# A change to a kernel

A Trainium2 kernel in raw Bass. Each change is traced through the code before it is run; then its result is given, and at the end why.

## The inputs

The reference program's inputs, by name, type and shape:

~~~text
x: float32 [8, 256, 512]
ctx_2048: float32 [8, 256, 512]
L0_xattn_Wi: float32 [1536, 16]
L0_xattn_bi: float32 [16]
L0_xattn_Wf: float32 [1536, 16]
L0_xattn_bf: float32 [16]
L0_xattn_ln_scale: float32 [512]
L0_ffn_w_gate: float32 [2048, 512]
L0_ffn_w_up: float32 [2048, 512]
L0_ffn_w_down: float32 [512, 2048]
~~~

## The kernel

This version passes the check below. Parts that the changes do not touch are left out, as marked.

~~~python
import concourse.bass as bass
from concourse import mybir
from contextlib import ExitStack
F32 = mybir.dt.float32
BF16 = mybir.dt.bfloat16
I32 = mybir.dt.int32
FP8 = mybir.dt.float8e4
ALU = mybir.AluOpType
ACT = mybir.ActivationFunctionType
AX = mybir.AxisListType
P = 128
B, S, E = 8, 256, 512
NH, DH = 16, 32
HC = E // P
HPC = P // DH
NCH = S // P
# ... lines 17 to 19 left out
MXB = 32
VW = DH + 1
SPLIT = 3
DROW = 32
GK = 2 * NH
UN = 1024
# ... lines 26 to 29 left out
NEG = -1e30
D_MAX = 1e18
EXPO = 0x7F800000
W_UNIT = 2.0 ** -4
INV_W = float(252 << 23)
W_SLOPE = 2.0 ** 22 * 0.8125
W_BASE = 2.0 ** 23 * 0.5625 * W_UNIT
W_LOW = -6.0 * W_UNIT
W_HIGH = (2.0 ** 23 * 2.1875 + 6.0) * W_UNIT
INV_A = float((254 - 4) << 23)
ACT_MAX = 7.5 * 2.0 ** -6
W_OUT = 1.0 / (4.0 * W_UNIT)
A_OUT = 16.0
PW = 1024
# ... lines 44 to 50 stand in the diff
    def at(self, step, k):
        return step * self.per + k + 1
    def two_back(self, step, k):
        first = isinstance(step, int) and step == 0
        return self.at(step, max(k - 1, 0) if first else k - 1)
    def unit(self, w):
        return self.at(w, 1)
    def unit_before(self, w, n):
        return self.at(0, 0) if isinstance(w, int) and w < n else self.at(w, 1 - n)
class Chain:
    def __init__(self, eng, sem, per):
        self.eng, self.sem, self.per = eng, sem, per
        self.base = self.k = self.before = 0
    def link(self, ins):
        self.tag(ins)
        self.wait()
# ... lines 67 to 69 left out
    def wait(self):
        self.eng.wait_ge(self.sem, self.base + self.k)
    def enter(self, rounds):
        if self.k:
            self.before, self.k = self.k, 0
        self.base = rounds * self.per + self.before
    def again(self):
        assert self.k == self.per, self.k
        self.k = 0
    def leave(self, rounds):
        self.base, self.k = self.before + rounds * self.per, 0
def kernel_body(nc, x, ctx_in, wi, bi, wf, bf, ln_scale, w_gate, w_up, w_down,
# ... lines 82 to 91 left out
    with ExitStack() as st:
        def sb(name, shape, dt=F32):
            return st.enter_context(nc.sbuf_tensor(name, shape, dt))
        def sem(name):
            return st.enter_context(nc.semaphore(name))
        def stage(name, per=1):
            stages.append(Stage(sem(name), per))
            return stages[-1]
        x1_dram = nc.dram_tensor("x1_scratch", [TILES, P, E], F32, kind="Internal").ap()
        gs_dram = nc.dram_tensor("gate_split_scratch", [2 * SPLIT, P, S], BF16, kind="Internal").ap()
# ... lines 102 to 116 stand in the diff
        qTa = sb("qTa", [P, B, HC, S])
        kTa = sb("kTa", [P, B, HC, S])
# ... lines 119 to 123 left out
        sq = early_part(0).rearrange("p c (h d) -> p c h d", d=DH)
# ... lines 125 to 133 left out
        gT = sb("gT", [P, NCH + 1, P])
        movt = sb("movt", [P, HPC, HC * P], BF16)
# ... lines 136 to 155 stand in the diff
        mv2 = sb("mv2", [P, NCH, 2])
        rs2 = sb("rs2", [P, NCH])
# ... lines 158 to 163 left out
        x8 = sb("x8", [P, NCH * E], FP8)
        xc = sb("xc", [P, NCH * E], BF16)
# ... lines 166 to 172 stand in the diff
        winv = [sb(f"winv{u}", [P, UB]) for u in range(2)]
        pam = sb("pam", [P, PB])
# ... lines 175 to 189 left out
        psA = st.enter_context(nc.psum_tensor("psA", [P, HPC, 512], F32))
        psB = [st.enter_context(nc.psum_tensor(f"psB{i}", [P, 512], F32)) for i in range(2)]
        psC = [st.enter_context(nc.psum_tensor(f"psC{i}", [P, 512], F32)) for i in range(2)]
# ... lines 193 to 202 left out
        dve_ffn_step = sem("dve_ffn_step")
# ... lines 204 to 209 stand in the diff
        mv_ready = stage("mv_ready")
# ... lines 211 to 234 left out
        wT_ev = stage("wT_ev")
# ... lines 236 to 242 left out
        qs_ready = stage("qs_ready")
# ... lines 244 to 249 left out
        h_done = stage("h_done", 8)
        inter_done = stage("inter_done")
# ... lines 252 to 257 stand in the diff
        x1_st = sem("x1_st")
# ... lines 259 to 264 left out
        xqT_ev = stage("xqT_ev")
# ... lines 266 to 282 left out
        def spread(ap, n, width=MXB):
            return ap.unsqueeze(2).broadcast_to([P, n, width])
        def settle(eng):
            eng.sem_inc(waits_carried, 1)
        def pipeline(chain, eng, step):
            step(0, 0, 0, True, False)
            with eng.Fori(0, B // 2 - 1) as i:
                for q in range(2):
                    if chain and q == 0:
                        chain.enter(i)
                    step(2 * i + q + 1, 1 - q, i + q, False, False)
                if chain:
# ... lines 295 to 300 stand in the diff
        @block.sync
        def _(sp):
# ... lines 303 to 317 left out
            for k in range(2):
                sp.dma_start(wgt[:, :, NH * k:NH * (k + 1)], (wi_v, wf_v)[k]).then_inc(const_ld, 16)
# ... lines 320 to 435 left out
        def _(gp):
# ... lines 437 to 439 left out
            nc.gpsimd.affine_select(out=ident[:, :], in_=ident[:, :], compare_op=ALU.not_equal, fill=1.0,
                                    base=0, pattern=[[-1, P]], channel_multiplier=1).then_inc(pool_init, 1)
            gp.wait_ge(pool_init, 2)
            nc.gpsimd.tensor_copy(identb[:, :], ident[:, :]).then_inc(pool_init, 1)
            ch = Chain(gp, pool_pre_step, 2 * POOL_PRE)
# ... lines 445 to 450 left out
            def x_rsqrt(b):
                gp.wait_ge(mv_ready.sem, mv_ready.at(b, 1))
                gp.wait_ge(qn_ready.sem, qn_ready.at(b, 0))
                rsqrt(ch, rs1[:, :], mv[:, :, 1], rt1[:, :], mv[:, :, 0], nm1[:, :],
                      nb1[:, :]).then_inc(rs_ready.sem, 1)
            def scale_w(w, p):
                gp.wait_ge(inv_ready.sem, inv_ready.unit(w))
                gp.wait_ge(wn_ready.sem, wn_ready.unit_before(w, 2))
                settle(gp)
                nc.gpsimd.tensor_tensor(blocks(wy[p][:, :]), blocks(wraw[p][:, :]), spread(winv[p][:, :], UB),
# ... lines 461 to 468 stand in the diff
                    for s in range(SPLIT):
                        if done:
                            gp.wait_ge(hot_step, done)
                        nc.gpsimd.affine_select(out=hot[:, :], in_=hot[:, :], compare_op=ALU.not_equal, fill=1.0,
                                                base=-(DROW * slot + SPLIT + HC * s), pattern=[[-1, HC]],
                                                channel_multiplier=1).then_inc(hot_step, 1)
                        done += 1
                nc.gpsimd.tensor_tensor(cen[:, :], cen[:, :], ident[:, :], ALU.add).then_inc(pool_init, 1)
            def gate_weights():
                gp.wait_ge(const_ld, 16 * 5)
# ... lines 479 to 487 stand in the diff
            pipeline(ch, gp, pre_step)
            scale_w(B, 0)
# ... lines 490 to 499 stand in the diff
                ch.link(nc.gpsimd.tensor_tensor(hn, hn, lns[:, :].unsqueeze(1).broadcast_to([P, NCH, E]), ALU.mult))
# ... lines 501 to 504 left out
                nc.gpsimd.tensor_tensor(x1, hn, xr, ALU.add).then_inc(x1_ready.sem, 1)
# ... lines 506 to 510 left out
            def weigh(b, p):
                gp.wait_ge(gT_ev, 1)
                gp.wait_ge(vp_ready.sem, vp_ready.at(b, 1))
                gp.wait_ge(state_mm.sem, state_mm.at(b, 0))
                settle(gp)
                nc.gpsimd.tensor_tensor(vw[:, :, :].rearrange("p (i j) d -> p i j d", j=HPC),
# ... lines 517 to 547 stand in the diff
                gp.wait_ge(pT_mm.sem, pT_mm.two_back(t, h))
                settle(gp)
                nc.gpsimd.tensor_tensor(blocks(pd[h]), blocks(pc[h]),
                                        spread(ps4[h][:, :], PB), ALU.mult).then_inc(pq_ready.sem, 1)
            def add_x1(t, p, n):
# ... lines 553 to 556 left out
                nc.gpsimd.tensor_tensor(yo[p], x1r[p], ya[p], ALU.add).then_inc(y_out.sem, 1)
# ... lines 558 to 573 left out
        def _(act):
            act.preload_act_table_set("natural_log_exp_and_others")
            def x_norm(b, p):
                act.wait_ge(rs_ready.sem, rs_ready.at(b, 1))
                for c in range(NCH):
                    last = nc.scalar.activation(xt[p][:, c, :], xt[p][:, c, :], ACT.Identity, scale=rs1[:, c:c + 1],
                                                bias=nb1[:, c:c + 1])
                last.then_inc(qn_ready.sem, 1)
            def copy_T(b, k):
                act.wait_ge(tr_done.sem, tr_done.at(b, k + 1))
                for c in range(NCH):
                    last = nc.scalar.activation((qTa, kTa)[k][:, b, :, c * P:(c + 1) * P],
                                                psA[:, 2 * k + c, :].rearrange("p (i t) -> p i t", i=HC), ACT.Copy)
# ... lines 587 to 593 stand in the diff
                nc.scalar.activation((WgT, WuT)[which][:, :, bass.ts(b, 2 * P)],
                                     psC[1][:, :].bitcast(BF16).rearrange("p (c t) -> p c t", c=HC),
                                     ACT.Copy).then_inc(wT_ev.sem, 1)
            def evac_down(w, b):
                act.wait_ge(wT_mm.sem, wT_mm.unit(w))
# ... lines 599 to 608 stand in the diff
            act.wait_ge(dve_init, 1)
            x_norm(0, 0)
# ... lines 611 to 626 left out
            nc.scalar.activation(ab, ab, ACT.Ln, bias=ones[:, 0:1]).then_inc(ls_ready, 1)
            def copy_v(b, p, c):
                act.wait_ge(v_mm.sem, v_mm.at(b, c + 1))
                if c == 0:
                    act.wait_ge(h_done.sem, h_done.at(b - 1, 0) if not isinstance(b, int) or b else h_done.at(0, 0))
                nc.scalar.activation(vp[p][:, c, :, 0:DH], psC[0][:, :].rearrange("p (h d) -> p h d", d=DH),
                                     ACT.Copy).then_inc(vp_ready.sem, 1)
# ... lines 634 to 637 left out
            nc.scalar.activation(e2, nms, ACT.Exp).then_inc(gexp_ready, 1)
            act.wait_ge(split_ready, 1)
            nc.scalar.activation(wj[:, 0:P], ga[:, 0:P], ACT.Exp, bias=ng[:, P - 1:P]).then_inc(gexp_ready, 1)
            act.wait_ge(gexp_ready, 1)
            nc.scalar.activation(g5, ng[:, P:S], ACT.Exp, bias=gmx[:, P - 1:P]).then_inc(g5_ready, 1)
# ... lines 643 to 670 stand in the diff
                for c in range(NCH):
                    last = nc.scalar.activation(xn[:, c, :], x1[:, c, :], ACT.Identity, scale=rs2[:, c:c + 1],
                                                bias=nb2[:, c:c + 1])
                last.then_inc(xn_ready.sem, 1)
            def evac_xq(b):
# ... lines 676 to 713 stand in the diff
                nc.scalar.activation(sg, psA[:, 0:PC, :].rearrange("p a b -> p (a b)"), ACT.Silu,
                                     scale=W_OUT * A_OUT).then_inc(silu_done.sem, 1)
            def pT_copy(t, h):
                act.wait_ge(down_done.sem, down_done.two_back(t, h))
                act.wait_ge(pT_mm.sem, pT_mm.at(t, h + 1))
                nc.scalar.activation(pTs[h], psB[h][:, :].bitcast(BF16), ACT.Copy).then_inc(pT_ev.sem, 1)
            def y_copy(t, p):
                act.wait_ge(down_done.sem, down_done.at(t, 2))
                act.wait_ge(y_out.sem, y_out.at(t, 0))
                nc.scalar.activation(ya[p], psC[p][:, :], ACT.Copy,
                                     scale=(W_OUT * A_OUT) ** 2).then_inc(y_ev.sem, 1)
            def tile(t, p):
                for h in range(2):
# ... lines 727 to 735 stand in the diff
            evac_xq(B - 1)
            with act.Fori(0, TILES // 2 - 1) as i:
# ... lines 738 to 740 left out
                pT_copy(TILES - 1, h)
# ... lines 742 to 750 stand in the diff
            ve.wait_ge(dve_gate_step, 2)
            for j in range(HPC):
# ... lines 753 to 758 left out
            ch = Chain(ve, dve_pre_step, 2 * DVE_PRE)
# ... lines 760 to 765 left out
            def w_front(w, p, n):
                ve.wait_ge(w_ld[p], 16 * n + 16)
                ch.link(reduce_blocks(blocks(wraw[p][:, :]), wam[p][:, :]))
                ch.link(power(wam[p][:, :], ws4[p][:, :]))
# ... lines 770 to 783 stand in the diff
                nc.vector.tensor_tensor(blocks(wq[p][:, :]), blocks(wq[p][:, :]), spread(ws4[p][:, :], UB),
# ... lines 785 to 790 stand in the diff
                ve.wait_ge(st_ready.sem, st_ready.at(b, 1))
                ve.wait_ge(rs_ready.sem, rs_ready.at(b, 0))
                settle(ve)
                for c in range(NCH):
# ... lines 795 to 806 stand in the diff
            pipeline(ch, ve, pre_step)
            ch = Chain(ve, dve_gate_step, 0)
# ... lines 809 to 814 left out
            ve.wait_ge(hot_step, 2 * NCH * SPLIT)
            nc.vector.tensor_copy(movt[:, :, :].rearrange("p j (i t) -> p j i t", t=P),
                                  hot[:, :].unsqueeze(1).unsqueeze(3).broadcast_to([P, HPC, HC, P])).then_inc(tables_ready, 1)
# ... lines 818 to 824 stand in the diff
            ch.link(nc.vector.tensor_scalar(ng, gmx, -1.0, None, ALU.mult))
            nc.vector.tensor_tensor(nms, ng, fc, ALU.subtract).then_inc(decay_ready, 1)
# ... lines 827 to 832 left out
            ch.wait()
# ... lines 834 to 837 left out
            w_pow(B + 1, 1)
# ... lines 839 to 850 stand in the diff
                ch.wait()
# ... lines 852 to 855 left out
                nc.vector.scalar_tensor_tensor(out=sm[:, 0], in0=sm[:, 1], scalar=EPS, in1=sm[:, 1],
                                               op0=ALU.mult, op1=ALU.mult)
# ... lines 858 to 868 stand in the diff
                for c in range(NCH):
# ... lines 870 to 875 left out
            def x1_round(b):
                flat = xn.rearrange("p c e -> p (c e)")
                ve.wait_ge(xn_ready.sem, xn_ready.at(b, 1))
                ch.link(reduce_blocks(blocks(flat), xam[:, :]))
                ve.wait_ge(xq_ready.sem, xq_ready.at(b, 0))
# ... lines 881 to 885 left out
                ve.wait_ge(xqT_mm.sem, xqT_mm.at(b, 0))
                settle(ve)
# ... lines 888 to 926 stand in the diff
                ve.wait_ge(up_done.sem, up_done.at(t, h + 1))
                nc.vector.tensor_tensor(pr, sg, psA[:, PC:2 * PC, :].rearrange("p a b -> p (a b)"),
                                        ALU.mult).then_inc(p_ready.sem, 1)
                ve.wait_ge(p_ready.sem, p_ready.at(t, h + 1))
                fch.link(reduce_blocks(blocks(pr), pam[:, :]))
                ve.wait_ge(pq_ready.sem, pq_ready.two_back(t, h))
                fch.link(power(pam[:, :], ps4[h][:, :]))
                inverse(ps4[h][:, :], pinv[:, :], INV_A).then_inc(s4_ready.sem, 1)
                ve.wait_ge(s4_ready.sem, s4_ready.at(t, h + 1))
# ... lines 936 to 955 left out
        def _(pe):
# ... lines 957 to 992 left out
            def w_transpose(w, p, order):
                pe.wait_ge(wT_ev.sem, wT_ev.unit_before(w, 1))
                pe.wait_ge(wq_ready.sem, wq_ready.unit(w))
                dst = psC[1][:, :].bitcast(BF16)
                for s, d in order:
                    last = nc.tensor.transpose(dst[:, d * P:(d + 1) * P], wq[p][:, s * P:(s + 1) * P], identb[:, :])
                last.then_inc(wT_mm.sem, 1)
            rows_order = [(t * HC + c, c * 2 + t) for c in range(HC) for t in range(2)]
# ... lines 1001 to 1028 left out
            def state(b):
                pe.wait_ge(ctc_ld, 16 * b + 16)
                pe.wait_ge(vp_ready.sem, vp_ready.at(b, 2))
                pe.wait_ge(vw_ready.sem, vw_ready.at(b, 1))
                for h in range(NH):
                    i4, j = divmod(h, HPC)
                    last = nc.tensor.matmul(psC[0][DH * j:DH * (j + 1), i4 * VW:(i4 + 1) * VW],
                                            ctc[:, DH * h:DH * (h + 1)], vw[:, h, :], start=True, stop=True)
                last.then_inc(state_mm.sem, 1)
            def qk(b, c):
                pe.wait_ge(h_ev.sem, h_ev.at(b, c))
                settle(pe)
                for i4 in range(HC):
                    for j in range(HPC):
                        r = slice(DH * j, DH * (j + 1))
                        last = nc.tensor.matmul(psA[:, j, i4 * P:(i4 + 1) * P], kTa[r, b, i4, c * P:(c + 1) * P],
                                                qTa[r, b, i4, c * P:(c + 1) * P], start=True, stop=True)
                        if i4 == HC - 1:
                            last.then_inc(qk_done.sem, 1)
            def decay(b, p, n):
                c, j = divmod(n, HPC)
                if n == 0:
                    pe.wait_ge(d_ld, 16 * NCH * (1 + SPLIT) * b + 16 * NCH * (1 + SPLIT))
# ... lines 1052 to 1058 stand in the diff
            def heads(b, p, n):
                c, j = divmod(n, HPC)
                if j == 0:
# ... lines 1062 to 1077 stand in the diff
                pe.wait_ge(xq_ready.sem, xq_ready.at(b, 1))
                dst = psC[1][:, :].bitcast(BF16)
                for k in range(NCH * HC):
# ... lines 1081 to 1119 stand in the diff
            pe.wait_ge(gexp_ready, 2)
            for k in range(NCH + 1):
                src = e2[:, k * P:(k + 1) * P] if k < NCH else wj[:, 0:P]
# ... lines 1123 to 1134 stand in the diff
                pe.wait_ge(silu_done.sem, silu_done.at(t, h))
                for a in range(PC):
# ... lines 1137 to 1164 left out
            def tile(t, b, q):
                for h in range(2):
                    p_transpose(t - 1, h)
                    gate(t, b, q, h)
                    up(t, b, q, h)
# ... lines 1170 to 1179 stand in the diff
            with pe.Fori(0, TILES // 2 - 1) as i:
                for p in range(2):
# ... lines 1182 to 1205 left out
~~~

## The check

Each version is built for the chip and then run in the instruction-level simulator with its race detector on. The run must end, and the outputs must be finite and agree with the reference within bounds. A version can fail by a data race, a semaphore race, a deadlock, NaN or inf, wrong values, a read of memory that it has not written, or a refusal by the build. The simulator fills memory that was never written with NaN and refuses most reads of bytes that still belong to an earlier tile.

## Change 1, to the kernel above

~~~diff
--- before.py
+++ after.py
@@ -44,7 +44,7 @@
 PC = PW // E
 PK = PW // P
 PB = PW // MXB
-DVE_PRE, DVE_LINKS, FFN_LINKS, POOL_PRE, POOL_LINKS = 3, 15, 6, 2, 3
+DVE_PRE, DVE_LINKS, FFN_LINKS, POOL_PRE, POOL_LINKS = 3, 15, 6, 2, 6
 class Stage:
     def __init__(self, sem, per):
         self.sem, self.per = sem, per
@@ -102,15 +102,13 @@
         g5_dram = nc.dram_tensor("gate_carry_scratch", [P, P], F32, kind="Internal").ap()
         ident = sb("ident", [P, P])
         identb = sb("identb", [P, P], BF16)
-        mask = sb("mask", [P, HC, P], BF16)
+        mask = sb("mask", [P, P], BF16)
         hot = sb("hot", [P, HC], BF16)
-        wgt = sb("wgt", [P, 3 * HC, GK])
         brow = sb("brow", [1, GK])
         cen = sb("cen", [P, P])
         lns = sb("lns", [P, E])
-        mhalf = sb("mhalf", [P, NCH * NH])
+        mhalf = sb("mhalf", [P, NCH])
         wbase = sb("wbase", [P, 1])
-        ones = sb("ones", [P, S])
         WgT = sb("WgT", [P, HC, INNER], BF16)
         WuT = sb("WuT", [P, HC, INNER], BF16)
         WdT = sb("WdT", [P, IC, E], BF16)
@@ -136,20 +134,22 @@
         statt = sb("statt", [P, HPC, P], BF16)
         g5b = sb("g5b", [P, HC, P])
         ctc = sb("ctc", [P, E])
-        qs = sb("qs", [P, HC, P])
-        Sst = sb("Sst", [P, HC, VW])
+        qs = [sb(f"qs{p}", [P, HC, P]) for p in range(2)]
+        Sst = [sb(f"Sst{p}", [P, HC, VW]) for p in range(2)]
         vp = [sb(f"vp{p}", [P, NCH, NH, VW]) for p in range(2)]
         vw = sb("vw", [P, NH, VW])
         Dt = [sb(f"Dt{n}", [P, HC * P]) for n in range(2)]
-        CT = [sb(f"CT{n}", [P, HC * P]) for n in range(2)]
-        hf = sb("hf", [P, NCH, NH, VW])
-        gn = qs[:, :, :].rearrange("p (a c) t -> p a c t", a=2)
+        CT = [sb(f"CT{n}", [P, HC * P]) for n in range(HPC)]
+        hf = [sb(f"hf{p}", [P, NCH, NH, VW]) for p in range(2)]
+        wgt = vw[:, :, :].rearrange("p h d -> p (h d)")[:, 0:3 * HC * GK].rearrange("p (c k) -> p c k", k=GK)
+        ones = qs[0][:, 0:NCH, :].rearrange("p a t -> p (a t)")
+        gn = qs[1][:, :, :].rearrange("p (a c) t -> p a c t", a=2)
         ig, ab = (Dt[0][:, k * S:(k + 1) * S] for k in range(2))
         mn, f2 = (Dt[1][:, k * S:(k + 1) * S] for k in range(2))
         ga, gmx = (CT[0][:, k * S:(k + 1) * S] for k in range(2))
         ng = CT[1][:, 0:S]
         fc, nms, e2, wj, g5 = mn, ab, ig, f2, ab[:, 0:P]
-        spl = hf[:, :, :, :].rearrange("p c h d -> p (c h d)")[:, 0:SPLIT * S].bitcast(BF16) \
+        spl = hf[0][:, :, :, :].rearrange("p c h d -> p (c h d)")[:, 0:SPLIT * S].bitcast(BF16) \
             .rearrange("p (s t) -> p s t", t=S)
         sm = sb("sm", [P, 5, NCH, NH])
         st2 = sb("st2", [P, NCH, 6])
@@ -166,7 +166,7 @@
         xd = xc
         wraw = [sb(f"wraw{u}", [P, UN]) for u in range(2)]
         wy = [sb(f"wy{u}", [P, UN]) for u in range(2)]
-        wm = [sb(f"wm{u}", [P, UN]) for u in range(2)]
+        wm = sb("wm", [P, UN])
         wq = [sb(f"wq{u}", [P, UN], BF16) for u in range(2)]
         wam = [sb(f"wam{u}", [P, UB]) for u in range(2)]
         ws4 = [sb(f"ws4{u}", [P, UB]) for u in range(2)]
@@ -204,6 +204,7 @@
         pool_pre_step = sem("pool_pre_step")
         pool_step = sem("pool_step")
         act_gate_step = sem("act_gate_step")
+        act_step = sem("act_step")
         x_ld = [sem(f"x_ld{p}") for p in range(2)]
         c_ld = [sem(f"c_ld{p}") for p in range(2)]
         st_ready = stage("st_ready")
@@ -252,6 +253,7 @@
         h_ev = stage("h_ev", 2)
         sq_ready = stage("sq_ready")
         hv_ready = stage("hv_ready")
+        he_ready = stage("he_ready")
         hr_ready = stage("hr_ready")
         hn_ready = stage("hn_ready")
         x1_ready = stage("x1_ready")
@@ -295,6 +297,20 @@
                     chain.again()
             if chain:
                 chain.leave(B // 2 - 1)
+            step(B - 1, 1, B // 2 - 1, False, True)
+        def pipeline2(chain, eng, step):
+            step(0, 0, 0, True, False)
+            step(1, 1, 0, False, False)
+            with eng.Fori(0, B // 2 - 2) as i:
+                for q in range(2):
+                    if chain and q == 0:
+                        chain.enter(i)
+                    step(2 * i + q + 2, q, i + 1, False, False)
+                if chain:
+                    chain.again()
+            if chain:
+                chain.leave(B // 2 - 2)
+            step(B - 2, 0, B // 2 - 1, False, False)
             step(B - 1, 1, B // 2 - 1, False, True)
         def after(p, n):
             return 1 - p, n + p
@@ -461,8 +477,8 @@
                                         ALU.mult).then_inc(y_ready.sem, 1)
             def tables():
                 gp.wait_ge(dve_init, 1)
-                nc.gpsimd.affine_select(out=mask[:, :, :], in_=mask[:, :, :], compare_op=ALU.is_ge, fill=NEG,
-                                        base=0, pattern=[[0, HC], [1, P]],
+                nc.gpsimd.affine_select(out=mask[:, :], in_=mask[:, :], compare_op=ALU.is_ge, fill=NEG,
+                                        base=0, pattern=[[1, P]],
                                         channel_multiplier=-1).then_inc(tables_ready, 1)
                 done = 0
                 for slot in range(2 * NCH):
@@ -479,9 +495,9 @@
                 nc.gpsimd.tensor_tensor(wgt[:, HC:2 * HC, :], wgt[:, HC:2 * HC, :], wgt[:, 2 * HC:3 * HC, :],
                                         ALU.add).then_inc(wgt_ready, 1)
             def pre_step(b, p, n, first, last):
+                if not last:
+                    x_rsqrt(b + 1)
                 scale_w(b, p)
-                if not last:
-                    x_rsqrt(b + 1)
             x_rsqrt(0)
             tables()
             gate_weights()
@@ -490,10 +506,13 @@
             scale_w(B + 1, 1)
             ch = Chain(gp, pool_step, 2 * POOL_LINKS)
             def head_rsqrt(b):
-                gp.wait_ge(hv_ready.sem, hv_ready.at(b, 1))
-                nc.gpsimd.tensor_tensor(sm[:, 4, :, :].rearrange("p c h -> p (c h)"),
-                                        sm[:, 3, :, :].rearrange("p c h -> p (c h)"), mhalf[:, :],
-                                        ALU.pow).then_inc(hr_ready.sem, 1)
+                var, guess, half, root = (sm[:, k] for k in (3, 4, 2, 0))
+                gp.wait_ge(he_ready.sem, he_ready.at(b, 1))
+                ch.link(nc.gpsimd.tensor_tensor(half, guess, guess, ALU.mult))
+                ch.link(nc.gpsimd.tensor_tensor(half, half, var, ALU.mult))
+                settle(gp)
+                ch.link(nc.gpsimd.tensor_scalar(half, half, -0.5, 1.5, ALU.mult, ALU.add))
+                nc.gpsimd.tensor_tensor(root, guess, half, ALU.mult).then_inc(hr_ready.sem, 1)
             def residual(b):
                 hn = sq.rearrange("p c h d -> p c (h d)")
                 gp.wait_ge(hn_ready.sem, hn_ready.at(b, 1))
@@ -517,31 +536,35 @@
                                         vp[p][:, 0, :, :].rearrange("p (i j) d -> p i j d", j=HPC),
                                         gT[:, NCH, bass.ts(b, NH)].rearrange("p (j i) -> p i j", i=HC).unsqueeze(3)
                                         .broadcast_to([P, HC, HPC, VW]), ALU.mult).then_inc(vw_ready.sem, 1)
-            def carry_q(b):
+            def carry_q(b, p):
                 gp.wait_ge(g5b_ld, 16 * HPC * b + 16 * HPC)
-                gp.wait_ge(inter_done.sem, inter_done.at(b, 0))
+                if not (isinstance(b, int) and b < 2):
+                    gp.wait_ge(inter_done.sem, inter_done.at(b, -1))
                 settle(gp)
-                nc.gpsimd.tensor_tensor(qs[:, :, :], qTa[:, b, :, P:S], g5b[:, :, :], ALU.mult).then_inc(qs_ready.sem, 1)
+                nc.gpsimd.tensor_tensor(qs[p][:, :, :], qTa[:, b, :, P:S], g5b[:, :, :], ALU.mult).then_inc(qs_ready.sem, 1)
             def back_x(b):
                 gp.wait_ge(xc_ready.sem, xc_ready.at(b, 1))
                 settle(gp)
                 nc.gpsimd.tensor_tensor(blocks(xd[:, :]), blocks(xc[:, :]), spread(xs4[:, :], XB),
                                         ALU.mult).then_inc(xq_ready.sem, 1)
             def step(b, p, n, first, last):
+                if not first:
+                    head_rsqrt(b - 1)
                 if not last:
                     scale_w(2 * b + B + 2, 0)
                 if not first:
-                    head_rsqrt(b - 1)
                     residual(b - 1)
+                if not last:
+                    weigh(b + 1, 1 - p)
+                    carry_q(b + 1, 1 - p)
+                if not first:
                     x1_rsqrt(b - 1)
                 if not last:
                     scale_w(2 * b + B + 3, 1)
-                    weigh(b + 1, 1 - p)
-                    carry_q(b + 1)
                 if not first:
                     back_x(b - 1)
             weigh(0, 0)
-            carry_q(0)
+            carry_q(0, 0)
             pipeline(ch, gp, step)
             def back_p(t, h):
                 gp.wait_ge(q_ready.sem, q_ready.at(t, h + 1))
@@ -587,7 +610,7 @@
                 last.then_inc(tr_ev.sem, 1)
             def round_const(w, p):
                 act.wait_ge(pow_ready.sem, pow_ready.unit(w))
-                nc.scalar.activation(wm[p][:, :], wm[p][:, :], ACT.Identity, scale=W_SLOPE,
+                nc.scalar.activation(wm[:, :], wm[:, :], ACT.Identity, scale=W_SLOPE,
                                      bias=wbase[:, 0:1]).then_inc(m_ready.sem, 1)
             def evac_gate_up(w, which, b):
                 act.wait_ge(wT_mm.sem, wT_mm.unit(w))
@@ -599,10 +622,10 @@
                 nc.scalar.activation(WdT[:, bass.ts(b, 2), :].rearrange("p a b -> p (a b)"), psC[1][:, :].bitcast(BF16),
                                      ACT.Copy).then_inc(wT_ev.sem, 1)
             def pre_step(b, p, n, first, last):
+                if not last:
+                    x_norm(b + 1, 1 - p)
                 copy_T(b, 0)
                 copy_T(b, 1)
-                if not last:
-                    x_norm(b + 1, 1 - p)
                 round_const(b, p)
                 if not first:
                     evac_down(b - 1, b - 1)
@@ -643,28 +666,35 @@
             act.wait_ge(gT_mm, 1)
             nc.scalar.activation(gT[:, :, :].rearrange("p a t -> p (a t)"), psB[1][:, 0:(NCH + 1) * P],
                                  ACT.Copy).then_inc(gT_ev, 1)
-            def copy_state(b):
-                act.wait_ge(inter_done.sem, inter_done.at(b, 0))
+            ch = Chain(act, act_step, 2)
+            def head_power(b):
+                act.wait_ge(hv_ready.sem, hv_ready.at(b, 1))
+                ch.link(nc.scalar.activation(sm[:, 4], sm[:, 3], ACT.Ln))
+                nc.scalar.activation(sm[:, 4], sm[:, 4], ACT.Exp, scale=-0.5).then_inc(he_ready.sem, 1)
+            def copy_state(b, p):
+                if not (isinstance(b, int) and b < 2):
+                    act.wait_ge(inter_done.sem, inter_done.at(b, -1))
                 act.wait_ge(state_mm.sem, state_mm.at(b, 1))
-                nc.scalar.activation(Sst[:, :, :].rearrange("p i d -> p (i d)"), psC[0][:, 0:HC * VW],
+                nc.scalar.activation(Sst[p][:, :, :].rearrange("p i d -> p (i d)"), psC[0][:, 0:HC * VW],
                                      ACT.Copy, scale=float(DH) ** -0.5).then_inc(state_ev.sem, 1)
             def exps(b, n):
                 act.wait_ge(c_ready.sem, c_ready.at(b, max(n - 1, 0)))
                 act.wait_ge(d_mm.sem, d_mm.at(b, n + 1))
                 nc.scalar.activation(Dt[n % 2][:, :], psB[n % 2][:, :], ACT.Exp).then_inc(d_exp.sem, 1)
-            def copy_h(b, c):
-                act.wait_ge(hn_ready.sem, hn_ready.at(b, 0))
+            def copy_h(b, p, c):
+                if c == 0 and not (isinstance(b, int) and b < 2):
+                    act.wait_ge(hn_ready.sem, hn_ready.at(b, -1))
                 if c == 0:
                     act.wait_ge(h_done.sem, h_done.at(b, HPC))
                 else:
                     act.wait_ge(inter_done.sem, inter_done.at(b, 1))
-                nc.scalar.activation(hf[:, c, :, :].rearrange("p (i j) d -> p j i d", j=HPC),
+                nc.scalar.activation(hf[p][:, c, :, :].rearrange("p (i j) d -> p j i d", j=HPC),
                                      psA[:, :, 0:HC * VW].rearrange("p j (i d) -> p j i d", d=VW),
                                      ACT.Copy).then_inc(h_ev.sem, 1)
-            def square(b):
+            def square(b, p):
                 act.wait_ge(h_ev.sem, h_ev.at(b, 2))
                 act.wait_ge(x1_ready.sem, x1_ready.at(b, 0))
-                nc.scalar.activation(sq, hf[:, :, :, 0:DH], ACT.Square).then_inc(sq_ready.sem, 1)
+                nc.scalar.activation(sq, hf[p][:, :, :, 0:DH], ACT.Square).then_inc(sq_ready.sem, 1)
             def x1_norm(b):
                 act.wait_ge(rs2_ready.sem, rs2_ready.at(b, 1))
                 act.wait_ge(xc_ready.sem, xc_ready.at(b, 0))
@@ -676,38 +706,39 @@
                 act.wait_ge(xqT_mm.sem, xqT_mm.at(b, 1))
                 nc.scalar.activation(spent_b[:, b, 0:NCH * E], psC[1][:, :].bitcast(BF16), ACT.Copy).then_inc(xqT_ev.sem, 1)
             def step(b, p, n, first, last):
-                if not first:
-                    square(b - 1)
                 exps(b, 0)
                 exps(b, 1)
-                if not last:
-                    copy_v(b + 1, 1 - p, 0)
                 exps(b, 2)
                 exps(b, 3)
-                evac_gate_up(2 * b + B + 1, 1, b)
-                if not last:
-                    round_const(2 * b + B + 2, 0)
                 exps(b, 4)
-                copy_h(b, 0)
-                if not first:
-                    x1_norm(b - 1)
+                copy_h(b, p, 0)
                 exps(b, 5)
+                if not first:
+                    head_power(b - 1)
+                if not last:
+                    copy_v(b + 1, 1 - p, 0)
+                evac_gate_up(2 * b + B, 0, b)
+                if not first and not (isinstance(b, int) and b == 1):
+                    evac_xq(b - 2)
                 if not last:
                     copy_v(b + 1, 1 - p, 1)
                 exps(b, 6)
-                if not last:
-                    evac_gate_up(2 * b + B + 2, 0, b + 1)
                 exps(b, 7)
                 if not last:
-                    copy_state(b + 1)
+                    round_const(2 * b + B + 2, 0)
+                copy_h(b, p, 1)
+                if not first:
+                    x1_norm(b - 1)
+                square(b, p)
+                if not last:
+                    copy_state(b + 1, 1 - p)
+                evac_gate_up(2 * b + B + 1, 1, b)
+                if not last:
                     round_const(2 * b + B + 3, 1)
-                copy_h(b, 1)
-                if not first:
-                    evac_xq(b - 1)
+            copy_state(0, 0)
             round_const(B + 1, 1)
-            copy_state(0)
-            evac_gate_up(B, 0, 0)
-            pipeline(None, act, step)
+            pipeline2(ch, act, step)
+            head_power(B - 1)
             def silu(t, h):
                 act.wait_ge(p_ready.sem, p_ready.at(t, h))
                 act.wait_ge(gate_done.sem, gate_done.at(t, h + 1))
@@ -727,9 +758,9 @@
                     pT_copy(t - 1, h)
                     silu(t, h)
                 y_copy(t - 1, p)
-            square(B - 1)
             act.preload_act_table_set("silu_and_others")
             silu(0, 0)
+            evac_xq(B - 2)
             silu(0, 1)
             x1_norm(B - 1)
             tile(1, 0)
@@ -742,9 +773,9 @@
             y_copy(TILES - 1, 1)
         @block.vector
         def _(ve):
-            nc.vector.memset(mask[:, :, :], 0.0)
+            nc.vector.memset(mask[:, :], 0.0)
             nc.vector.memset(hot[:, :], 0.0)
-            nc.vector.memset(ones[:, :], 1.0)
+            nc.vector.memset(ones, 1.0)
             nc.vector.memset(wbase[:, :], W_BASE)
             nc.vector.memset(cen[:, :], 0.0).then_inc(dve_gate_step, 1)
             nc.vector.memset(statt[:, :, :], 0.0).then_inc(dve_gate_step, 1)
@@ -770,14 +801,14 @@
                 inverse(ws4[p][:, :], winv[p][:, :], INV_W).then_inc(inv_ready.sem, 1)
             def w_pow(w, p):
                 ve.wait_ge(y_ready.sem, y_ready.unit(w))
-                nc.vector.tensor_scalar(wm[p][:, :].bitcast(I32), wy[p][:, :].bitcast(I32), EXPO, None,
+                nc.vector.tensor_scalar(wm[:, :].bitcast(I32), wy[p][:, :].bitcast(I32), EXPO, None,
                                         ALU.bitwise_and).then_inc(pow_ready.sem, 1)
             def w_round(w, p):
                 ve.wait_ge(m_ready.sem, m_ready.unit(w))
-                ch.link(nc.vector.scalar_tensor_tensor(out=wy[p][:, :], in0=wy[p][:, :], scalar=W_LOW, in1=wm[p][:, :],
+                ch.link(nc.vector.scalar_tensor_tensor(out=wy[p][:, :], in0=wy[p][:, :], scalar=W_LOW, in1=wm[:, :],
                                                        op0=ALU.max, op1=ALU.add))
                 ve.wait_ge(wT_mm.sem, wT_mm.unit_before(w, 2))
-                nc.vector.scalar_tensor_tensor(out=wq[p][:, :], in0=wy[p][:, :], scalar=W_HIGH, in1=wm[p][:, :],
+                nc.vector.scalar_tensor_tensor(out=wq[p][:, :], in0=wy[p][:, :], scalar=W_HIGH, in1=wm[:, :],
                                                op0=ALU.min, op1=ALU.subtract).then_inc(wn_ready.sem, 1)
             def w_back(w, p):
                 ve.wait_ge(wn_ready.sem, wn_ready.unit(w))
@@ -785,6 +816,7 @@
                                         ALU.mult).then_inc(wq_ready.sem, 1)
             def x_stats(b, p, n):
                 ve.wait_ge(x_ld[p], 16 * n + 16)
+                ve.wait_ge(mv_ready.sem, mv_ready.at(b, 0))
                 for c in range(NCH):
                     last = nc.vector.bn_stats(stt[:, c, :], xt[p][:, c, :])
                 last.then_inc(st_ready.sem, 1)
@@ -795,12 +827,11 @@
                     last = nc.vector.bn_aggr(mv[:, c, :], stt[:, c, :])
                 last.then_inc(mv_ready.sem, 1)
             def pre_step(b, p, n, first, last):
+                if not last:
+                    x_stats(b + 1, *after(p, n))
                 w_front(b, p, n)
                 if not first:
                     w_round(b - 1, 1 - p)
-                if not last:
-                    x_stats(b + 1, *after(p, n))
-                if not first:
                     w_back(b - 1, 1 - p)
                 w_pow(b, p)
             x_stats(0, 0, 0)
@@ -818,7 +849,7 @@
             ve.wait_ge(ls_ready, 1)
             ch.link(nc.vector.scalar_tensor_tensor(out=f2[:, :], in0=mn[:, :], scalar=-1.0, in1=ab[:, :],
                                                    op0=ALU.mult, op1=ALU.subtract))
-            ch.link(nc.vector.tensor_tensor_scan(fc, ones[:, :], f2, 0.0, ALU.mult, ALU.add))
+            ch.link(nc.vector.tensor_tensor_scan(fc, ones, f2, 0.0, ALU.mult, ALU.add))
             ch.link(nc.vector.tensor_tensor(ga, ig, fc, ALU.subtract))
             ch.link(nc.vector.tensor_tensor_scan(gmx, ga, ga, -3e38, ALU.max, ALU.max))
             nc.vector.tensor_scalar(spl[:, 0, :], gmx, -1.0, None, ALU.mult)
@@ -839,12 +870,12 @@
             ch = Chain(ve, dve_step, 2 * DVE_LINKS)
             def c_mult(b, n):
                 ve.wait_ge(qk_done.sem, qk_done.at(b, n + 1))
-                ve.wait_ge(h_done.sem, h_done.at(b, max(n - 1, 0)))
+                ve.wait_ge(h_done.sem, h_done.at(b, max(n - HPC + 1, 0)))
                 ve.wait_ge(d_exp.sem, d_exp.at(b, n + 1))
-                nc.vector.scalar_tensor_tensor(out=CT[n % 2][:, :], in0=psA[:, n % HPC, :], scalar=float(DH) ** -0.5,
+                nc.vector.scalar_tensor_tensor(out=CT[n % HPC][:, :], in0=psA[:, n % HPC, :], scalar=float(DH) ** -0.5,
                                                in1=Dt[n % 2][:, :], op0=ALU.mult, op1=ALU.mult).then_inc(c_ready.sem, 1)
-            def head_var(b):
-                n = hf[:, :, :, DH]
+            def head_var(b, p):
+                n = hf[p][:, :, :, DH]
                 ve.wait_ge(h_ev.sem, h_ev.at(b, 2))
                 ch.tag(nc.vector.scalar_tensor_tensor(out=sm[:, 0], in0=n, scalar=-1.0, in1=n, op0=ALU.mult, op1=ALU.max))
                 ve.wait_ge(sq_ready.sem, sq_ready.at(b, 1))
@@ -858,11 +889,11 @@
                 ch.link(nc.vector.reduce_sum(sm[:, 2], sq, AX.X))
                 nc.vector.scalar_tensor_tensor(out=sm[:, 3], in0=sm[:, 2], scalar=1.0 / DH, in1=sm[:, 0],
                                                op0=ALU.mult, op1=ALU.add).then_inc(hv_ready.sem, 1)
-            def head_norm(b):
+            def head_norm(b, p):
                 ve.wait_ge(hr_ready.sem, hr_ready.at(b, 1))
                 nc.vector.tensor_tensor(sq.rearrange("p c h d -> p (c h) d"),
-                                        hf[:, :, :, 0:DH].rearrange("p c h d -> p (c h) d"),
-                                        spread(sm[:, 4].rearrange("p c h -> p (c h)"), NCH * NH),
+                                        hf[p][:, :, :, 0:DH].rearrange("p c h d -> p (c h) d"),
+                                        spread(sm[:, 0].rearrange("p c h -> p (c h)"), NCH * NH),
                                         ALU.mult).then_inc(hn_ready.sem, 1)
             def x1_stats(b):
                 ve.wait_ge(x1_ready.sem, x1_ready.at(b, 1))
@@ -888,39 +919,33 @@
                 nc.vector.tensor_scalar(xc[:, :], x8[:, :], ACT_MAX, -ACT_MAX, ALU.min,
                                         ALU.max).then_inc(xc_ready.sem, 1)
             def step(b, p, n, first, last):
+                for k in range(HPC):
+                    c_mult(b, k)
+                if not first:
+                    head_var(b - 1, 1 - p)
                 if not last:
                     w_front(2 * b + B + 2, 0, b + B // 2 + 1)
-                if not first:
-                    head_var(b - 1)
-                c_mult(b, 0)
-                c_mult(b, 1)
                 w_round(2 * b + B + 1, 1)
-                c_mult(b, 2)
-                if not first:
-                    head_norm(b - 1)
+                if not first:
+                    head_norm(b - 1, 1 - p)
                 w_back(2 * b + B + 1, 1)
-                c_mult(b, 3)
+                for k in range(HPC, 2 * HPC):
+                    c_mult(b, k)
                 if not last:
                     w_pow(2 * b + B + 2, 0)
                 if not first:
                     x1_stats(b - 1)
-                c_mult(b, 4)
                 if not last:
                     w_front(2 * b + B + 3, 1, b + B // 2 + 1)
-                c_mult(b, 5)
-                if not last:
                     w_round(2 * b + B + 2, 0)
+                    w_back(2 * b + B + 2, 0)
                 if not first:
                     x1_round(b - 1)
-                c_mult(b, 6)
-                if not last:
-                    w_back(2 * b + B + 2, 0)
-                c_mult(b, 7)
                 if not last:
                     w_pow(2 * b + B + 3, 1)
             pipeline(ch, ve, step)
-            head_var(B - 1)
-            head_norm(B - 1)
+            head_var(B - 1, 1)
+            head_norm(B - 1, 1)
             fch = Chain(ve, dve_ffn_step, 2 * FFN_LINKS)
             def pair(t, h):
                 ve.wait_ge(silu_done.sem, silu_done.at(t, h + 1))
@@ -1052,7 +1077,7 @@
                 if not (isinstance(b, int) and b == 0 and n < 2):
                     pe.wait_ge(d_exp.sem, d_exp.at(b, n - 1))
                 r = slice(DROW * (2 * p + c), DROW * (2 * p + c + 1))
-                nc.tensor.matmul(psB[n % 2][:, :], identb[:, :], mask[:, :, :].rearrange("p i t -> p (i t)"),
+                nc.tensor.matmul(psB[n % 2][:, :].rearrange("p (i t) -> p i t", i=HC), identb[:, :], mask[:, :].unsqueeze(1).broadcast_to([P, HC, P]),
                                  start=True, stop=False, skip_group_check=True)
                 nc.tensor.matmul(psB[n % 2][:, :], statt[r, j, :], movt[r, j, :], start=False, stop=True,
                                  skip_group_check=True).then_inc(d_mm.sem, 1)
@@ -1062,16 +1087,16 @@
                     pe.wait_ge(vp_ready.sem, vp_ready.at(b, c + 1))
                 pe.wait_ge(c_ready.sem, c_ready.at(b, n + 1))
                 for i4 in range(HC):
-                    last = nc.tensor.matmul(psA[:, j, i4 * VW:(i4 + 1) * VW], CT[n % 2][:, i4 * P:(i4 + 1) * P],
+                    last = nc.tensor.matmul(psA[:, j, i4 * VW:(i4 + 1) * VW], CT[n % HPC][:, i4 * P:(i4 + 1) * P],
                                             vp[p][:, c, HPC * i4 + j, :], start=i4 == 0, stop=c == 0, skip_group_check=True)
                 last.then_inc(h_done.sem, 1)
-            def inter(b):
+            def inter(b, p):
                 pe.wait_ge(state_ev.sem, state_ev.at(b, 1))
                 pe.wait_ge(qs_ready.sem, qs_ready.at(b, 1))
                 for i4 in range(HC):
                     for j in range(HPC):
                         r = slice(DH * j, DH * (j + 1))
-                        last = nc.tensor.matmul(psA[:, j, i4 * VW:(i4 + 1) * VW], qs[r, i4, :], Sst[r, i4, :],
+                        last = nc.tensor.matmul(psA[:, j, i4 * VW:(i4 + 1) * VW], qs[p][r, i4, :], Sst[p][r, i4, :],
                                                 start=False, stop=True, skip_group_check=True)
                 last.then_inc(inter_done.sem, 1)
             def x_transpose(b):
@@ -1081,39 +1106,34 @@
                     last = nc.tensor.transpose(dst[:, k * P:(k + 1) * P], xd[:, k * P:(k + 1) * P], identb[:, :])
                 last.then_inc(xqT_mm.sem, 1)
             def step(b, p, n, first, last):
-                qk(b, 0)
-                heads(b, p, 0)
-                decay(b, p, 2)
+                for k in range(HPC):
+                    heads(b, p, k)
+                    decay(b, p, k + 2)
                 if not last:
                     centre(b + 1, 0)
-                heads(b, p, 1)
-                decay(b, p, 3)
-                heads(b, p, 2)
-                decay(b, p, 4)
-                if not first:
-                    pe.wait_ge(xqT_ev.sem, xqT_ev.at(b - 1, 0))
-                w_transpose(2 * b + B + 1, 1, rows_order)
-                heads(b, p, 3)
-                decay(b, p, 5)
                 qk(b, 1)
+                w_transpose(2 * b + B, 0, rows_order)
+                if b >= 2:
+                    pe.wait_ge(wT_ev.sem, wT_ev.unit(2 * b + B))
+                    x_transpose(b - 2)
                 if not last:
                     centre(b + 1, 1)
                 heads(b, p, 4)
                 decay(b, p, 6)
                 heads(b, p, 5)
                 decay(b, p, 7)
-                if not last:
-                    w_transpose(2 * b + B + 2, 0, rows_order)
-                    state(b + 1)
                 heads(b, p, 6)
                 heads(b, p, 7)
-                inter(b)
-                if not first:
-                    pe.wait_ge(wT_ev.sem, wT_ev.unit(2 * b + B + (1 if last else 2)))
-                    x_transpose(b - 1)
+                inter(b, p)
+                if not last:
+                    state(b + 1)
+                if b >= 2:
+                    pe.wait_ge(xqT_ev.sem, xqT_ev.at(b - 2, 1))
+                w_transpose(2 * b + B + 1, 1, rows_order)
                 if not last:
                     decay(b + 1, 1 - p, 0)
                     decay(b + 1, 1 - p, 1)
+                    qk(b + 1, 0)
             pe.wait_ge(pool_init, 4)
             centre(0, 0)
             centre(0, 1)
@@ -1123,12 +1143,12 @@
                 last = nc.tensor.transpose(psB[1][:, k * P:(k + 1) * P], src, ident[:, :])
             last.then_inc(gT_mm, 1)
             state(0)
-            w_transpose(B, 0, rows_order)
             pe.wait_ge(tables_ready, 2)
             pe.wait_ge(ls_ready, 1)
             decay(0, 0, 0)
             pe.wait_ge(gT_ev, 1)
             decay(0, 0, 1)
+            qk(0, 0)
             for b in range(B):
                 step(b, b % 2, b // 2, b == 0, b == B - 1)
             def gate(t, b, q, h):
@@ -1170,10 +1190,12 @@
                     down(t - 1, 1 - q, h)
             pe.wait_ge(h_ev.sem, h_ev.at(B - 1, 2))
             pe.wait_ge(wT_ev.sem, wT_ev.unit(3 * B - 1))
-            pe.wait_ge(xqT_ev.sem, xqT_ev.at(B - 2, 1))
             for h in range(2):
                 gate(0, 0, 0, h)
                 up(0, 0, 0, h)
+                if h == 0:
+                    x_transpose(B - 2)
+                    pe.wait_ge(xqT_ev.sem, xqT_ev.at(B - 2, 1))
             tile(1, 0, 1)
             x_transpose(B - 1)
             pe.wait_ge(xqT_ev.sem, xqT_ev.at(B - 1, 1))
~~~

### Trace

1. The hunks in order.
 - `POOL_LINKS` goes 3 to 6.
 - `mask` loses its HC axis. `wgt` moves onto `vw`, `ones` onto `qs[0]`, `gn` onto `qs[1]`, and `mhalf` shrinks.
 - `qs`, `Sst` and `hf` become pairs, `CT` becomes four tiles, and `wm` becomes one.
 - New: `act_step`, `he_ready`, `pipeline2`.
 - GpSimd: the order of `pre_step` and `step`, a Newton `head_rsqrt`, and `carry_q`.
 - ScalarE: `head_power`, `copy_state`, `copy_h`, `square`, and the orders.
 - VectorE: the `x_stats` wait, `c_mult` on `CT[n % HPC]`, and the orders.
 - PE: broadcast `mask`, `inter`, `qk(b+1, 0)` moved to the end of a step, and `x_transpose` delayed to b-2.

2. Do the aliases fit? `vw` holds 16*33 = 528 floats and `wgt` needs 3*4*32 = 384. `ones` takes 2*128 = 256 of the 512 in `qs[0]`. Each is defined after its host, and the loads, `memset(ones, 1.0)` and `gate_weights` write through the same names.
 Can a main-phase write come before the last read? `weigh(0,0)` waits `gT_ev`, and `carry_q(0,0)` waits `g5b_ld`, which descends from the gate results. Both sit downstream of the scan and the gate products.
 SBUF adds 2048+528+4096+4224 = 10896 bytes and frees about 7.5 KB. The growth is near 3.3 KB, and the total cannot be formed.

3. Does one `wm` suffice? The main VectorE order is `w_round(2b+B+1)`, `w_back`, `w_pow(2b+B+2)`, `w_round(2b+B+2)`, `w_back`, `w_pow(2b+B+3)`. Each `w_back` waits `wn_ready`, the increment of the last reader of `wm`. The pre steps end in `w_round(b-1)`, `w_back(b-1)`, `w_pow(b)`. Some lines between the phases are left out. Since `w_pow(B+1, 1)` is the last line before `ch = Chain(ve, dve_step, ...)`, block B's rounding must lie before it: no later line performs it.

4. Counts. `Stage.at` has `+ 1`, so a wait for "none yet" is on 1. `pipeline2` runs 0, 1, then two trips for 2..5, then 6 and 7. The ScalarE chain has 1 link in step 1, 2 per trip (per = 2), base 1+4 = 5 after `leave`, then 6, 7, and 8 for `head_power(B - 1)`. That agrees. GpSimd adds three links in `head_rsqrt`: 3+3 = 6.

5. Is `sm` safe? `head_var` fills slots 0..3; ScalarE Ln/Exp writes slot 4 after `hv_ready`. GpSimd after `he_ready` writes slot 2 and slot 0. Slot 2's last reader incremented `hv_ready`. `head_norm` reads slot 0 after `hr_ready`. The next `head_var` follows `x1_stats`, which waits `x1_ready`, itself after `hn_ready`. The arithmetic is g*(1.5 - 0.5*v*g*g), the Newton step for v^-1/2. Links separate the GpSimd dependences. Ln and Exp share the preloaded set, per the Trainium skill's ScalarE: Activation LUTs.

6. Are the pair buffers guarded? `copy_h(2,0,0)` waits `hn_ready.at(2,-1)` = 2: the initial 1 plus `head_norm(0)`. `copy_state(2,0)` and `carry_q(2,0)` wait `inter_done` 2, so `inter(0)` is done. For b<2 no earlier user exists except gate data, whose consumers precede `d_mm`. On GpSimd the loop's b is not an int, so its first trip does carry the wait.

7. `CT`: `c_mult` n=4 waits `h_done.at(b,1)`, so head 0 has read `CT[0]`; n=7 waits 4. For n<4 it waits `at(b,0)`, all of the previous batch. `Dt`: `exps` 4 waits three products, so c2 has read `Dt[0]`. psA: `qk(b+1,0)` waits `h_ev.at(b+1,0)`, meaning `copy_h` c=1 of b has drained all four banks. `qk(0,0)` precedes the loop under the same trivial wait that it had.

8. psC[1] in a middle step b=4: `w_transpose(16)` waits the evacuation of 15; `x_transpose(2)` waits `wT_ev.unit(16)`; `w_transpose(17)` waits `xqT_ev.at(2,1)`. ScalarE evacuates 16, then xq(2), then 17: the same sequence. Steps 0 and 1 skip the x part on both engines.

9. Does a middle step cycle? VectorE's `head_norm(b-1)` needs `head_power(b-1)`, placed after `exps` 5. That needs c0..c3 (before it on VectorE) and decay 5 after head 3. `copy_h` c=0 needs four heads, which need c0..c3. `head_power` needs `head_var(b-1)`, placed before `head_norm`. GpSimd then passes `head_rsqrt`, and `scale_w` gets `inv_ready` from the earlier `w_front`.
 `copy_v` c=0 needs `centre(b+1,0)`, issued after decay 5. `exps` 6 needs c4, which follows `w_back` and `qk(b,1)`; neither needs `exps` 6. `round_const(2b+B+2)` needs `w_pow` after c7, and c7 needs `exps` 7, issued before it. `x1_norm(b-1)` needs `x1_rsqrt` after `weigh` and `carry_q`; these need `copy_v` and g5b only. `copy_state(b+1)` needs `state`, issued after `inter`, and `w_transpose(2b+B+1)` does not block that. No cycle. The SP queue's order is left out.

10. Pre phase: x statistics of b+1 come first. They need `xt` freed by the transposes of b-1, and ScalarE copied those in step b-1. `rs_ready.at(b+1,0)` comes from GpSimd's `x_rsqrt(b)`, first in its step b-1. The new `mv_ready.at(b,0)` wait protects `stt`.

11. The end: does delaying x(6) block? PE does gate and up h=0, then `x_transpose(6)`, then waits. ScalarE does `silu(0,0)`, then `evac_xq(B-2)`. psC[1] is free after `wT_ev.unit(23)`. `x1_round(7)` waits the transpose of 6, which needs only `back_x(6)` from step 7. `head_power(7)` follows ScalarE's step 7, and VectorE's `head_var(7)` needs only `square(7)` from that step. It ends.

12. Mask operand: moving [128, 4, 128] with a zero step in dim 1 and the output viewed as [128, 4, 128]: 512 columns, one bank, partitions still from dim 0. The sum is the earlier one.

13. No fault was found. The riskiest new access is `qk(b+1, 0)` overwriting psA at the end of a step; `pe.wait_ge(h_ev.sem, h_ev.at(b, c))` closes it. Remaining doubt lies in the hidden SP order and the early-buffer aliases. The forecast is a pass.

Verdict before the run: it passes the check (chance of passing: 75 in 100).

### Result

The version passed the check. It also gave the right result on a Trainium2 chip.

## Why change 1 passed

A near version deadlocked:

~~~text
DeadlockException: Deadlock detected!
simulate(): machine quiescent with 8 timeline(s) still parked — deadlock:
  Core 0: PL waits for ACT, ACT waits for DVE, DVE waits for PL.
  The program has branches, so an instruction said to be still to come may never run.
  Core 0: PL is stuck at I-783 (TensorTensor, kernel.py:511): he_ready (Sem166) is 1 and must be >= 2. ACT I-1370 (Activation, kernel.py:673) would add 1, but comes 5 instructions after I-1362, where ACT is stuck; 5 more instructions would add to it.
[cut]
~~~

From that version to this one (the hunks that bear on the fault; 5 others are left out):

~~~diff
--- before.py
+++ after.py
@@ -141,5 +141,5 @@
         Dt = [sb(f"Dt{n}", [P, HC * P]) for n in range(2)]
         CT = [sb(f"CT{n}", [P, HC * P]) for n in range(HPC)]
-        hf = sb("hf", [P, NCH, NH, VW])
+        hf = [sb(f"hf{p}", [P, NCH, NH, VW]) for p in range(2)]
         wgt = vw[:, :, :].rearrange("p h d -> p (h d)")[:, 0:3 * HC * GK].rearrange("p (c k) -> p c k", k=GK)
         ones = qs[0][:, 0:NCH, :].rearrange("p a t -> p (a t)")
@@ -682,17 +682,18 @@
                 act.wait_ge(d_mm.sem, d_mm.at(b, n + 1))
                 nc.scalar.activation(Dt[n % 2][:, :], psB[n % 2][:, :], ACT.Exp).then_inc(d_exp.sem, 1)
-            def copy_h(b, c):
-                act.wait_ge(hn_ready.sem, hn_ready.at(b, 0))
+            def copy_h(b, p, c):
+                if c == 0 and not (isinstance(b, int) and b < 2):
+                    act.wait_ge(hn_ready.sem, hn_ready.at(b, -1))
                 if c == 0:
                     act.wait_ge(h_done.sem, h_done.at(b, HPC))
                 else:
                     act.wait_ge(inter_done.sem, inter_done.at(b, 1))
-                nc.scalar.activation(hf[:, c, :, :].rearrange("p (i j) d -> p j i d", j=HPC),
+                nc.scalar.activation(hf[p][:, c, :, :].rearrange("p (i j) d -> p j i d", j=HPC),
                                      psA[:, :, 0:HC * VW].rearrange("p j (i d) -> p j i d", d=VW),
                                      ACT.Copy).then_inc(h_ev.sem, 1)
-            def square(b):
+            def square(b, p):
                 act.wait_ge(h_ev.sem, h_ev.at(b, 2))
                 act.wait_ge(x1_ready.sem, x1_ready.at(b, 0))
-                nc.scalar.activation(sq, hf[:, :, :, 0:DH], ACT.Square).then_inc(sq_ready.sem, 1)
+                nc.scalar.activation(sq, hf[p][:, :, :, 0:DH], ACT.Square).then_inc(sq_ready.sem, 1)
             def x1_norm(b):
                 act.wait_ge(rs2_ready.sem, rs2_ready.at(b, 1))
@@ -711,5 +712,5 @@
                 exps(b, 3)
                 exps(b, 4)
-                copy_h(b, 0)
+                copy_h(b, p, 0)
                 exps(b, 5)
                 if not first:
@@ -726,8 +727,8 @@
                 if not last:
                     round_const(2 * b + B + 2, 0)
-                copy_h(b, 1)
+                copy_h(b, p, 1)
                 if not first:
                     x1_norm(b - 1)
-                square(b)
+                square(b, p)
                 if not last:
                     copy_state(b + 1, 1 - p)
@@ -874,6 +875,6 @@
                 nc.vector.scalar_tensor_tensor(out=CT[n % HPC][:, :], in0=psA[:, n % HPC, :], scalar=float(DH) ** -0.5,
                                                in1=Dt[n % 2][:, :], op0=ALU.mult, op1=ALU.mult).then_inc(c_ready.sem, 1)
-            def head_var(b):
-                n = hf[:, :, :, DH]
+            def head_var(b, p):
+                n = hf[p][:, :, :, DH]
                 ve.wait_ge(h_ev.sem, h_ev.at(b, 2))
                 ch.tag(nc.vector.scalar_tensor_tensor(out=sm[:, 0], in0=n, scalar=-1.0, in1=n, op0=ALU.mult, op1=ALU.max))
@@ -889,8 +890,8 @@
                 nc.vector.scalar_tensor_tensor(out=sm[:, 3], in0=sm[:, 2], scalar=1.0 / DH, in1=sm[:, 0],
                                                op0=ALU.mult, op1=ALU.add).then_inc(hv_ready.sem, 1)
-            def head_norm(b):
+            def head_norm(b, p):
                 ve.wait_ge(hr_ready.sem, hr_ready.at(b, 1))
                 nc.vector.tensor_tensor(sq.rearrange("p c h d -> p (c h) d"),
-                                        hf[:, :, :, 0:DH].rearrange("p c h d -> p (c h) d"),
+                                        hf[p][:, :, :, 0:DH].rearrange("p c h d -> p (c h) d"),
                                         spread(sm[:, 0].rearrange("p c h -> p (c h)"), NCH * NH),
                                         ALU.mult).then_inc(hn_ready.sem, 1)
@@ -922,10 +923,10 @@
                     c_mult(b, k)
                 if not first:
-                    head_var(b - 1)
+                    head_var(b - 1, 1 - p)
                 if not last:
                     w_front(2 * b + B + 2, 0, b + B // 2 + 1)
                 w_round(2 * b + B + 1, 1)
                 if not first:
-                    head_norm(b - 1)
+                    head_norm(b - 1, 1 - p)
                 w_back(2 * b + B + 1, 1)
                 for k in range(HPC, 2 * HPC):
~~~

The easiest place to break is the new loop through `head_power(b - 1)`, which ScalarE issues after `copy_h(b, p, 0)` and `exps(b, 5)`. GpSimd's `head_rsqrt(b - 1)` waits for it on `he_ready`. VectorE's `head_norm(b - 1)` waits for GpSimd on `hr_ready` and increments `hn_ready`.

In the near version there was one `hf`, and every `copy_h` waited `hn_ready.at(b, 0)`. At b = 1 that is 2, the initial 1 plus `head_norm(0)`. ScalarE therefore needed `head_norm(0)` before it could reach the `head_power(0)` on which `head_norm(0)` depends. The message shows that ring: GpSimd holds at `he_ready` 1 of 2, and I-1370, which would add 1, comes 5 instructions after I-1362, where ScalarE is stuck. I-1362 is likely `copy_h(1, 0)`; the message does not name its wait.

Here `hf` is a pair, and the wait is `hn_ready.at(b, -1)`, skipped for b < 2. `copy_h(1, 1, 0)` waits for no norm. `copy_h(2, 0, 0)` waits for 2, which `head_norm(0)` gives during VectorE's step 1. The readers `head_var`, `square` and `head_norm` take the same half. The deciding rule comes from the code: on one in-order queue, a wait must not depend on work queued behind it.

The trace in hindsight. The forecast was right. Steps 6 and 9 together decide it: 6 gives the `hn_ready` count of 2 for `copy_h(2,0,0)`, and 9 follows `head_power`. Step 9 leaves `copy_h`'s own `hn_ready` wait out of the cycle test, and step 13 ranks `qk(b+1, 0)` as riskiest.
Step 9 is false in "these need copy_v and g5b only": `weigh(b+1)` also waits `gT_ev` and `state_mm.at(b+1, 0)`, and `carry_q(b+1)` waits for `inter(b-1)`.
Step 11 is false in "needs only `square(7)`": `head_var(7)` also waits `h_ev.at(7, 2)`, 17. It is false too in "needs only `back_x(6)` from step 7": on PE the transpose of 6 stands behind the waits for `h_ev.at(B - 1, 2)` and `wT_ev.unit(3 * B - 1)`, which ScalarE's step 7 satisfies.
Steps 3, 4 and 10 rested partly on left-out lines. The pass settles the doubts over the SP order and the early aliases for the simulator, and the chip gave the right result.

To carry over. When a stage is moved behind a buffer copy on one engine's queue, follow that copy's free-the-buffer wait through the other engines and see whether it leads back to the moved stage. If a second buffer breaks the ring, check the shifted wait count and the first skipped trips.
